# A change to a kernel

A Trainium2 kernel in raw Bass. Each change is traced through the code before it is run; then its result is given, and at the end why.

## The inputs

From the reference program:

~~~python
kernel_name = 'mk_hybrid_d1_jaxref_r4_d6ac92'
~~~

The reference program's inputs, by name, type and shape:

~~~text
L0_attn_a_x: float32 [8, 512, 256]
L0_attn_a_qk_w: float32 [256, 512]
L0_attn_a_qk_b: float32 [512]
L0_attn_a_lepe_w: float32 [3, 256, 256]
L0_attn_a_lepe_b: float32 [256]
L0_attn_b_ln1_w: float32 [256]
L0_attn_b_ln1_b: float32 [256]
L0_attn_b_ln2_w: float32 [256]
L0_attn_b_ln2_b: float32 [256]
L0_attn_b_time_decay: float32 [256]
L0_attn_b_time_first: float32 [256]
L0_attn_b_time_mix_k: float32 [1, 1, 256]
L0_attn_b_time_mix_v: float32 [1, 1, 256]
L0_attn_b_time_mix_r: float32 [1, 1, 256]
L0_attn_b_w_key: float32 [256, 256]
L0_attn_b_w_value: float32 [256, 256]
L0_attn_b_w_recept: float32 [256, 256]
L0_attn_b_w_output: float32 [256, 256]
L0_attn_b_f_time_mix_k: float32 [1, 1, 256]
L0_attn_b_f_time_mix_r: float32 [1, 1, 256]
L0_attn_b_f_w_key: float32 [256, 1024]
L0_attn_b_f_w_recept: float32 [256, 256]
L0_attn_b_f_w_value: float32 [1024, 256]
L0_ffn_gate_w: float32 [8, 256]
L0_ffn_w1: float32 [8, 256, 512]
L0_ffn_w2: float32 [8, 512, 256]
L0_ffn_w3: float32 [8, 256, 512]
~~~

## The kernel

This version passes the check below. Parts that the changes do not touch are left out, as marked.

~~~python
import concourse.bass as bass
from concourse import mybir
from contextlib import ExitStack
from dataclasses import dataclass, replace
F32 = mybir.dt.float32
F32R = mybir.dt.float32r
I32 = mybir.dt.int32
U32 = mybir.dt.uint32
ALU = mybir.AluOpType
ACT = mybir.ActivationFunctionType
AXX = mybir.AxisListType.X
P = 128
B, N, C = 8, 512, 256
TB = N // P
T = B * TB
KC = C // P
# ... lines 17 to 20 left out
TOPK = 2
NBLK = TOPK * B * N // P + EX - 1
# ... lines 23 to 32 left out
NX = 4
FRONT = 2
PIECE = KC * H
PIECES = 6
F = 4 * C
FCH = F // P
# ... lines 39 to 64 left out
def is_first(b):
    return isinstance(b, int) and b == 0
def is_last(b):
    return isinstance(b, int) and b == B - 1
def wait_count(engine, sem, value):
    if isinstance(value, int) and value <= 0:
        return
    engine.wait_ge(sem, value)
# ... lines 73 to 75 left out
class OwnSteps:
    def __init__(self, engine, sem, per_round):
        self.engine, self.sem, self.per_round = engine, sem, per_round
        self.base, self.k = 0, 0
    def round(self, r):
        assert self.k in (0, self.per_round), (self.k, self.per_round)
        self.base, self.k = r * self.per_round, 0
    def link(self, ins, passed=None):
        self.k += 1
        ins.then_inc(self.sem, 1)
        self.engine.wait_ge(self.sem, self.base + self.k)
        if passed is not None:
            self.engine.sem_inc(passed, 1)
# ... lines 89 to 100 left out
        last = nc.vector.max(tp[:, j, :], lg[:, j, :])
    own.link(last, passed["dve"])
    for j in range(TB):
        last = nc.vector.max_index(ti[:, j, :], tp[:, j, :], lg[:, j, :])
# ... lines 105 to 111 left out
        last = nc.scalar.activation(ex[:, j, :], lg[:, j, :], ACT.Exp, bias=top[:, j:j + 1], accum_out=total[:, j:j + 1])
# ... lines 113 to 115 left out
        last = nc.scalar.activation(xg[:, j, C:RW], ex[:, j, :], ACT.Copy, scale=total[:, j:j + 1])
# ... lines 117 to 121 left out
class Shelf:
    def __init__(self, flat):
        self.flat, self.at = flat, 0
    def take(self, shape, dt=F32):
# ... lines 126 to 128 left out
        part = self.flat[:, self.at:self.at + width]
        self.at += width
        if dt is not F32:
            part = part.bitcast(dt)
# ... lines 133 to 137 left out
def keep_busy(nc, out, stationary, moving, times):
    for _ in range(times):
        nc.tensor.matmul(out, stationary, moving, start=True, stop=True)
# ... lines 141 to 174 left out
        self.earlier, self.rank, self.chosen = s.take([P, EX, TE]), s.take([P, EX, TE]), s.take([P, TOPK, EX, TE])
# ... lines 176 to 190 left out
        self.before, self.all = early_bank[:, 0:cells], early_bank[:, cells:2 * cells]
# ... lines 192 to 206 left out
    for part in r.earlier_late:
# ... lines 208 to 225 left out
    own.link(nc.vector.scalar_tensor_tensor(out=r.rank, in0=r.base.unsqueeze(2).to_broadcast([P, EX, TE]), scalar=float(P),
                                            in1=r.rank, op0=ALU.mult, op1=ALU.add))
# ... lines 228 to 284 left out
        last = nc.scalar.activation(r.sent[n % depth][:, :, j, :], r.block_hot[n % len(r.block_hot)][:, :, j, :], ACT.Copy,
                                    scale=const.token[:, t:t + 1])
# ... lines 287 to 302 left out
    earlier, rank, chosen = r.earlier_late[n], r.rank_late[n], r.chosen_late[n]
# ... lines 304 to 317 left out
        own.link(nc.vector.scalar_tensor_tensor(out=r.offset, in0=r.base, scalar=float(P), in1=r.total, op0=ALU.mult, op1=ALU.add))
def final_places(nc, own, r, const):
# ... lines 320 to 326 left out
    own.link(nc.vector.scalar_tensor_tensor(out=r.scored, in0=r.moved, scalar=1.0, in1=r.home, op0=ALU.mult, op1=ALU.mult,
                                            accum_out=r.dest))
    nc.vector.tensor_scalar(r.spot, const.blocks[:], r.dest, const.lane_of[:, 0:1], ALU.subtract, ALU.is_equal).then_inc(r.spot_ready, 1)
# ... lines 330 to 367 left out
    both, before, everyone = (r.both_early, r.before, r.all) if n == 0 else (r.both_late[n - 1], r.before_late[n - 1], r.all_late[n - 1])
# ... lines 369 to 386 left out
def load_expert(sp, ring, w_split, n, piece, done):
    for half in range(2):
        part = slice(half * PIECE // 2, (half + 1) * PIECE // 2)
        sp.dma_start(ring[:, n % NS, piece, part].bitcast(F32), w_split[n, :, piece, part].bitcast(F32)).then_inc(done, 16)
# ... lines 391 to 435 left out
def phase_attention(nc, x_dram, qk_w, qk_b, lepe_w, lepe_b, gate_s, cos_t, sin_t,
# ... lines 437 to 444 left out
    with ExitStack() as ctx:
        def sb(name, shape, dt=F32):
            return ctx.enter_context(nc.sbuf_tensor(name, shape, dt))
        def sem(name):
            sems.append(nc.alloc_semaphore(name))
            return sems[-1]
# ... lines 451 to 502 left out
        x0_in, x_in, w_in, tab_in = sem("a_x0_in"), sem("a_x_in"), sem("a_w_in"), sem("a_tab_in")
# ... lines 504 to 534 left out
        def _(sp):
            xv = x_dram.rearrange("b (t p) c -> p (b t) c", p=P)
            sp.dma_start(x[:, 0:TB, :], xv[:, 0:TB, :]).then_inc(x0_in, 16)
# ... lines 538 to 540 left out
            sp.dma_start(x[:, TB:2 * TB, :], xv[:, TB:2 * TB, :]).then_inc(x1_in, 16)
# ... lines 542 to 551 left out
            sp.dma_start(x[:, 2 * TB:, :], xv[:, 2 * TB:, :]).then_inc(x_in, 16)
# ... lines 553 to 759 left out
        def _(dve):
# ... lines 761 to 802 left out
            nc.vector.tensor_tensor(lepe_lo.rearrange("p t k n -> p t (k n)"), lepe_raw,
                                    lepe_hi.rearrange("p t k n -> p t (k n)").bitcast(F32), ALU.subtract).then_inc(lepe_ready, 1)
# ... lines 805 to 808 left out
            def weight_low(b, n):
                dve.wait_ge(whi_ready, 3 * b + n + 1)
                nc.vector.tensor_tensor(wlo[n][:], wraw[n][:], whi[n][:].bitcast(F32), ALU.subtract).then_inc(wlo_ready, 1)
            def low_extra(n):
                dve.wait_ge(whi_x_ready, n + 1)
                nc.vector.tensor_tensor(wlo_x[:], wraw_x[:], whi_x[:].bitcast(F32), ALU.subtract).then_inc(wlo_x_ready, 1)
# ... lines 815 to 817 left out
            def softmax_end(b):
                dve.wait_ge(exp_done, b)
                nc.vector.reciprocal(total[:], total[:]).then_inc(total_ready, 1)
            low_extra(0)
            dve.wait_ge(written, 16 * len(tables))
            def period(b, par):
# ... lines 824 to 858 left out
                if has_second(b):
                    dve.wait_ge(x_in, 16)
# ... lines 861 to 928 left out
        def _(pe):
# ... lines 930 to 960 left out
            def period(b, par):
                pe.wait_ge(t_emptied, round_next(b - 1) + 1 if not is_first(b) else 1)
# ... lines 963 to 1020 left out
            def wait_warm(times):
                keep_busy(nc, q2[:], xnT_hi[1][:, 0, 1:P + 1], xnT_hi[1][:, 0, 1:N + 1], times)
# ... lines 1023 to 1038 left out
def over_blocks(engine, body):
    assert NBLK % 4 == 3
    for i in range(7):
        body(i, i % 4)
    with engine.Fori(7, NBLK - 7, 4) as i:
        for n in range(4):
            body(i + n, (3 + n) % 4)
    for i in range(NBLK - 4, NBLK):
        body(i, i % 4)
def phase_experts(nc, tag, normed_dram, x_dram, stored, w_split, const, bank, passed, ring, first_in, placed, gathered, tables, tables_known, handed=None):
# ... lines 1049 to 1051 left out
    with ExitStack() as ctx:
        def sb(name, shape, dt=F32):
            return ctx.enter_context(nc.sbuf_tensor(tag + name, shape, dt))
        def sem(name):
            return ctx.enter_context(nc.semaphore(tag + name))
# ... lines 1057 to 1063 left out
        xT_hi, xT_lo = ([sb(f"xT_{part}{i}", [P, KC * P], F32R) for i in range(2)] for part in ("hi", "lo"))
        g = [sb(f"g{i}", [P, H]) for i in range(2)]
        h = [sb(f"h{i}", [P, H]) for i in range(2)]
        hT_hi, hT_lo = ([sb(f"hT_{part}{i}", [P, HC, P], F32R) for i in range(2)] for part in ("hi", "lo"))
        y = [sb(f"y{i}", [P, C])[:] for i in range(NX)]
        add_token = [sb(f"add_token{i}", [P, 1], U32) for i in range(NX)]
# ... lines 1070 to 1080 left out
        def column(t, i):
            return t[:, bass.ds(i, 1)] if not isinstance(i, int) else t[:, i:i + 1]
# ... lines 1083 to 1104 left out
        def _(pool):
            def gather(i, q):
                if not (isinstance(i, int) and i < NX):
                    pool.wait_ge(row_used, i - NX + 1)
# ... lines 1109 to 1112 left out
            def add(i, q):
                wait_apart(pool, y_evac, i + 1, passed["pool"])
                if not is_first(i):
# ... lines 1116 to 1118 left out
            for i in range(1, NX - 1):
# ... lines 1120 to 1125 left out
            def step(i, q):
                if not (isinstance(i, int) and i > NBLK - NX):
                    gather(i + NX - 1, (q + NX - 1) % NX)
                if not is_first(i):
                    add(i - 1, (q - 1) % NX)
            over_blocks(pool, step)
            if handed is None:
                add(NBLK - 1, (NBLK - 1) % NX)
                pool.wait_ge(added, 16 * NBLK)
        @block.scalar
        def _(act):
# ... lines 1137 to 1140 left out
            def evacuate_y(i, q):
                act.wait_ge(y_done, downs(i + 1))
                to, token = y[q], add_token[q]
                if handed is not None and isinstance(i, int) and i == NBLK - 1:
                    to, token = y_last[:], add_last
                elif not (isinstance(i, int) and i < NX):
                    act.wait_ge(added, 16 * (i - NX + 1))
# ... lines 1148 to 1156 left out
            def step(i, q):
                par = q % 2
                if not (isinstance(i, int) and i < 2):
                    evacuate_y(i - 2, (q - 2) % NX)
# ... lines 1161 to 1163 left out
                if not is_first(i):
                    evacuate_h(i - 1, 1 - par)
                if is_first(i):
                    act.wait_ge(tables.made, 1)
                if not (isinstance(i, int) and i == NBLK - 1):
                    give_weights(i + 1)
            over_blocks(act, step)
            evacuate_y(NBLK - 2, (NBLK - 2) % NX)
            evacuate_h(NBLK - 1, 0)
            evacuate_y(NBLK - 1, (NBLK - 1) % NX)
        @block.vector
        def _(dve):
# ... lines 1176 to 1179 left out
            def evacuate_x(i, par):
# ... lines 1181 to 1184 left out
                nc.vector.tensor_tensor(xT_lo[par][:], xt_bank[:, 0:C], xT_hi[par][:].bitcast(F32), ALU.subtract).then_inc(xT_ready, 1)
            def row_scores(i, q):
                hot_here = expert_hot[:, i, :] if isinstance(i, int) else expert_hot[:, bass.ds(i, 1), :].rearrange("p a e -> p (a e)")
                last = nc.vector.scalar_tensor_tensor(out=scored[:], in0=xs[q][:, C:RW], scalar=1.0, in1=hot_here,
                                                      op0=ALU.mult, op1=ALU.mult, accum_out=score[q % 2][:])
                if not (isinstance(i, int) and i >= NBLK - NX):
                    last = nc.vector.tensor_copy(gather_token[q][:], column(row_token, i + NX))
                last.then_inc(row_used, 1)
            def low_h(i, par):
                dve.wait_ge(hT_hi_ready, i + 1)
                nc.vector.tensor_tensor(hT_lo[par][:].rearrange("p k t -> p (k t)"), th_bank[par][:],
                                        hT_hi[par][:].rearrange("p k t -> p (k t)").bitcast(F32), ALU.subtract).then_inc(hT_ready, 1)
# ... lines 1197 to 1205 left out
            def step(i, q):
                par = q % 2
                if not is_first(i):
                    low_h(i - 1, 1 - par)
                if not (isinstance(i, int) and i == NBLK - 1):
                    evacuate_x(i + 1, 1 - par)
                    row_scores(i + 1, (q + 1) % NX)
# ... lines 1213 to 1218 left out
            low_h(NBLK - 1, 0)
        @block.tensor
        def _(pe):
            pe.sem_inc(y_done, 1)
            pe.wait_ge(first_in, 32 * PIECES)
            keep_busy(nc, y_bank[:], const.ones[:], ring[:, 0, 0, 0:H], 2)
            def transpose_x(i, q):
                pe.wait_ge(loaded[q], 4 * (i - q) + 16)
                wait_count(pe, xT_ready, i)
                for k in range(KC):
                    last = nc.tensor.transpose(xt_bank[:, k * P:(k + 1) * P], xs[q][:, k * P:(k + 1) * P], const.ident[:])
                last.then_inc(xt_done, 1)
            def weights(slot, piece):
                if isinstance(slot, int):
# ... lines 1233 to 1238 left out
            def up(n, slot, par, out, done):
                for k in range(KC):
                    hi, lo = (t[par][:, k * P:(k + 1) * P] for t in (xT_hi, xT_lo))
                    w_hi, w_lo = (weights(slot, 2 * n + part)[:, k * H:(k + 1) * H] for part in range(2))
# ... lines 1243 to 1263 left out
            keep_busy(nc, y_bank[:], const.ones[:], ring[:, 0, 0, 0:H], 2)
            def step(i, q):
                par = q % 2
                pe.wait_ge(xT_ready, i + 1)
                pe.wait_ge(w_given, i + 1)
# ... lines 1269 to 1281 stand in the diff
                    pe.reg_load(next_reg, column(slot_at, i + 1))
                else:
                    down(i - 1, 1 - par, 0 if isinstance(i, int) and i == 1 else slot_of(1 - par))
                if not (isinstance(i, int) and i == NBLK - 1):
                    pe.reg_mov(slot_reg[1 - par], next_reg)
            over_blocks(pe, step)
            transpose_h(NBLK - 1, 0)
            down(NBLK - 1, 0, slot_of(0))
def phase_mix(nc, vec, w_key, w_value, w_recept, w_output, f_w_key, f_w_recept, f_w_value, gate_s,
              x_in, x_from, normed_dram, x_to, x, xg, stored, idx, const, bank, passed, ring, first_in, w_split, placed, gathered, handed, front_adds, tables_made):
    ident, neg_half = const.ident, const.neg_half
    tbk, xb_ = bank[0:2], bank[2:8]
    y_last, add_last, added = handed
    CAP = 60.0
    with ExitStack() as ctx:
        def sb(name, shape, dt=F32):
            return ctx.enter_context(nc.sbuf_tensor("b_" + name, shape, dt))
        def sem(name):
            return ctx.enter_context(nc.semaphore("b_" + name))
        over = overlaid(nc, [(f"b_over{i}", [P, KC * N], F32R) for i in range(13)])
        flat = {n: sb(n, [P, KC * N])[:] for n in ("xk", "xv", "xr", "k", "v", "sg", "d1", "d2", "dv", "num", "rho", "den", "gT", "dT")}
        flat.update({n: sb(n, [P, KC * (N + 1)])[:] for n in ("xnT", "eps", "al", "be")})
        wk_s, wv_s, wr_s, wo_s, wf_s = (sb(f"w{n}", [P, KC, C]) for n in "kvrof")
        fv_s = sb("fv", [P, FCH, C])
        fk_hi, fk_lo = sb("fk_hi", [P, KC, F], F32R), sb("fk_lo", [P, KC, F], F32R)
# ... lines 1307 to 1311 left out
        both, scales, shifts = sb("both", [P, TB, 2]), sb("scales", [P, T, 2]), sb("shifts", [P, T, 2])
        xn = sb("xn", [P, TB, C])
        xk, xv, xr = (Shelf(flat[n]).take([P, KC, N]) for n in ("xk", "xv", "xr"))
        k, v, sg = (Shelf(flat[n]).take([P, KC, N]) for n in ("k", "v", "sg"))
        den, rho, d1, d2, dT = (Shelf(flat[n]).take([P, KC, N]) for n in ("den", "rho", "d1", "d2", "dT"))
        dv, num, gT = (Shelf(flat[n]).take([P, KC, N]) for n in ("dv", "num", "gT"))
        xnT, eps, al, be = (Shelf(flat[n]).take([P, KC, N + 1]) for n in ("xnT", "eps", "al", "be"))
# ... lines 1319 to 1321 left out
        hT, fs = sb("hT", [P, FCH, N]), sb("fs", [P, 2, N])
        blocks = shelve_tables([hT[:, 4 + 2 * i:6 + 2 * i, :].rearrange("p m n -> p (m n)") for i in range(2)], tables_made)
        fk_raw = hT[:, 0:KC * F // N, :].rearrange("p (k a) n -> p k (a n)", k=KC)
# ... lines 1325 to 1334 left out
        fk_hi_ready, fk_lo_ready, halved = sem("fk_hi_ready"), sem("fk_lo_ready"), sem("halved")
        xfk_hi_ready, xfk_lo_ready = sem("xfk_hi_ready"), sem("xfk_lo_ready")
        var_ready, rstd_ready = sem("var_ready"), sem("rstd_ready")
        var2_ready, rstd2_ready, varg_ready, rstdg_ready = sem("var2_ready"), sem("rstd2_ready"), sem("varg_ready"), sem("rstdg_ready")
# ... lines 1339 to 1345 stand in the diff
                                                            sem("xg_ready"))
        route = Route(flat["xnT"], flat["eps"], flat["al"], over[12][:], [o[:] for o in over[0:6]],
                      [flat["be"], xn[:].rearrange("p t c -> p (t c)"), flat["dT"]], [o[:] for o in over[6:12]],
                      (xb_[5], xb_[5], xb_[0]), placed, ((TE, T - CH), (T - CH, T)), (), sem)
        block = ctx.enter_context(nc.Block(no_gpsimd_drain=True))
        def static(b, value):
            return isinstance(b, int) and b == value
        def round_xn(b):
            return b if isinstance(b, int) and b < 2 else 3 if static(b, 2) else 4 * b - 7
        def round_xn2(b):
            return 2 if static(b, 0) else 4 * b - 1 if static(b, B - 1) else 4 * b
        def round_gate(b):
            return 4 * b + 2 if static(b, B - 1) else 4 * b + 4 if static(b, B - 2) else 4 * b + 5 if static(b, B - 3) else 4 * b + 6
        def has_next(b, n):
            return not (isinstance(b, int) and b + n >= B)
        def has_before(b, n):
            return not (isinstance(b, int) and b < n)
# ... lines 1363 to 1370 left out
        def _(sp):
            def load_weight(dst, src, done):
                sp.dma_start(dst, src.rearrange("(k p) n -> p k n", p=P)).then_inc(done, 16)
            sp.wait_ge(added, sp.value_load(front_adds[0:1, 0:1], min_val=16, max_val=16 * NBLK))
            for b in range(FRONT):
                sp.dma_start(sequence_tiles(x, b), token_rows(x_from, b)).then_inc(x_in[b], 16)
            for dst, src in ((wk_s[:], w_key), (wv_s[:], w_value), (wr_s[:], w_recept)):
                load_weight(dst, src, w_time_in)
            load_weight(fk_raw, f_w_key, fk_in)
            sp.wait_ge(added, 16 * NBLK)
            for b in range(FRONT, B):
                sp.dma_start(sequence_tiles(x, b), token_rows(x_from, b)).then_inc(x_in[2], 16)
# ... lines 1383 to 1403 left out
        def _(act):
# ... lines 1405 to 1433 left out
            def evacuate_xn(b):
                wait_count(act, mix_ready, 3 * b)
                evacuate_norm(xnT, "ln1_w", "ln1_b", round_xn(b))
            def evacuate_xn2(b):
                wait_count(act, mix2_ready, 2 * b)
                evacuate_norm(xn2T, "ln2_w", "ln2_b", round_xn2(b))
            def evacuate(b, n, dst, src):
                act.wait_ge(kvr_done, 6 * b + n + 1)
                f, scale = (ACT.Tanh, 0.5) if dst is sg else (ACT.Copy, 1.0)
                nc.scalar.activation(dst[:, n % 2, :], xb_[src][:], f, scale=scale).then_inc(kvr_evac, 1)
            def evacuate_k(b):
                wait_count(act, g_ready, b)
                evacuate(b, 0, k, 4)
                evacuate(b, 1, k, 5)
            def evacuate_v(b):
                evacuate(b, 2, v, 2)
                evacuate(b, 3, v, 3)
            def evacuate_r(b):
                evacuate(b, 4, sg, 0)
                evacuate(b, 5, sg, 1)
            def gaps_of_step(b):
                act.wait_ge(rho_ready, b + 1)
                act.wait_ge(prep, 5)
                for i in range(KC):
                    last = nc.scalar.activation(d2[:, i, :], rho[:, i, :], ACT.Relu, scale=-1.0, bias=ngap[:, i:i + 1])
                last.then_inc(expd, 1)
                for i in range(KC):
                    last = nc.scalar.activation(d1[:, i, :], rho[:, i, :], ACT.Relu, bias=gap[:, i:i + 1])
                last.then_inc(expd, 1)
            def weights_of_step(b):
                act.wait_ge(expd, 6 * b + 1)
                nc.scalar.activation(d2[:], d2[:], ACT.Exp, scale=-1.0).then_inc(expd, 1)
                act.wait_ge(expd, 6 * b + 2)
                nc.scalar.activation(d1[:], d1[:], ACT.Exp, scale=-1.0).then_inc(expd, 1)
            def weight_of_first(b):
                act.wait_ge(expd, 6 * b + 2)
                nc.scalar.activation(rho[:], rho[:], ACT.Relu, scale=-1.0, bias=cap[:]).then_inc(expd, 1)
                act.wait_ge(expd, 6 * b + 5)
                nc.scalar.activation(rho[:], rho[:], ACT.Exp, scale=-1.0, bias=cap[:]).then_inc(expd, 1)
            def high_key(b):
                act.wait_ge(mix2_ready, 2 * b + 1)
                nc.scalar.activation(xfk_hi[:], xfk[:], ACT.Copy).then_inc(xfk_hi_ready, 1)
            def hidden(b):
                wait_count(act, vk_done, 2 * b)
                for m in range(FCH):
                    act.wait_ge(fk_done, FCH * b + m + 1)
                    nc.scalar.activation(hT[:, m, :], xb_[m % 4][:], ACT.Relu).then_inc(h_relu, 1)
                    act.wait_ge(h_relu, FCH * b + m + 1)
                    nc.scalar.activation(hT[:, m, :], hT[:, m, :], ACT.Square).then_inc(h_ready, 1)
            def receptance(b):
                wait_count(act, x3_ready, 2 * b)
                for h in range(2):
                    act.wait_ge(fr_done, 2 * b + h + 1)
                    nc.scalar.activation(fs[:, h, :], xb_[4 + h][:], ACT.Tanh, scale=0.5).then_inc(fs_ready, 1)
# ... lines 1488 to 1504 left out
            evacuate_xn(0)
            norm(1)
            act.wait_ge(prep, 5)
            act.wait_ge(fk_in, 16)
# ... lines 1509 to 1519 stand in the diff
            act.wait_ge(w_in, 48)
            nc.scalar.activation(wo_s[:], wo_s[:], ACT.Copy, scale=0.5).then_inc(halved, 1)
            nc.scalar.activation(fv_s[:], fv_s[:], ACT.Copy, scale=0.5).then_inc(halved, 1)
            def period(b):
                if has_before(b, 2):
# ... lines 1525 to 1545 stand in the diff
                    row_finish(b - 2)
                if has_next(b, 2):
                    norm(b + 2)
                hidden(b)
                if has_next(b, 2):
# ... lines 1551 to 1554 left out
                if has_next(b, 1):
                    carry(b + 1)
                if static(b, B - 1):
# ... lines 1558 to 1577 left out
        def _(pool):
# ... lines 1579 to 1600 left out
            def add_channel(b, h):
# ... lines 1602 to 1604 left out
                xt = x[:, first:first + 2, :] if isinstance(b, int) else x[:, bass.ds(first, 2), :]
                nc.gpsimd.tensor_tensor(xt, xt, fs[:, h, :].rearrange("p (t c) -> p t c", c=C), ALU.add).then_inc(x3_ready, 1)
            pool.wait_ge(added, 16 * (NBLK - 1))
            nc.gpsimd.indirect_dma_start(x_from[:], bass.IndirectOffsetOnAxis(ap=add_last[:], axis=0), y_last[:], None,
                                         compute_op=ALU.add).then_inc(added, 16)
            rstd_in(0)
            nc.gpsimd.memset(cap[:], CAP).then_inc(prep, 1)
# ... lines 1612 to 1623 stand in the diff
                    rstd_in(b + 2)
                if has_before(b, 1):
                    add_channel(b - 1, 1)
                    rstd(mvg, shiftg, own_c, varg_ready, rstdg_ready, b - 1)
                if has_next(b, 1):
                    wait_apart(pool, num_ready, b + 2, passed["pool"])
# ... lines 1630 to 1635 left out
        def _(dve):
            f, m_, m2, e_, r_, w_, g_, s_ = (OwnSteps(dve, sm, n) for sm, n in (
# ... lines 1638 to 1646 left out
            def begin(b):
                f.round(b)
                statistics(lambda j: tile_of(x, b, j), bn, mv, f, var_ready)
            def mixes(own, src, outs, b, done):
                own.round(b)
                own.link(nc.vector.tensor_tensor(dT[:], src[:, :, 1:N + 1], src[:, :, 0:N], ALU.subtract))
                mixed(src, outs, b, done, 0)
            def mixed(src, outs, b, done, first):
                for n, (dst, m) in enumerate(outs, first):
                    if src is xnT:
                        wait_count(dve, kvr_done, 6 * b - 4 + 2 * n)
                    for i in range(KC):
                        last = nc.vector.scalar_tensor_tensor(out=dst[:, i, :], in0=dT[:, i, :], scalar=vec[m][:, i:i + 1],
                                                              in1=src[:, i, 0:N], op0=ALU.mult, op1=ALU.add)
                    last.then_inc(done, 1)
            def mix_time_key(b):
                dve.wait_ge(t_emptied, round_xn(b) + 1)
                mixes(m_, xnT, ((xk, "time_mix_k"),), b, mix_ready)
            def mix_time_rest(b):
                mixed(xnT, ((xv, "time_mix_v"), (xr, "time_mix_r")), b, mix_ready, 1)
            def mix_time(b):
                mix_time_key(b)
                mix_time_rest(b)
# ... lines 1670 to 1672 left out
            def low_key(b):
                dve.wait_ge(xfk_hi_ready, b + 1)
                nc.vector.tensor_tensor(xfk_lo[:], xfk[:], xfk_hi[:].bitcast(F32), ALU.subtract).then_inc(xfk_lo_ready, 1)
            def exponents(b):
                e_.round(b)
                for i in range(KC):
                    dve.wait_ge(kvr_evac, 6 * b + i + 1)
# ... lines 1680 to 1682 left out
                for i in range(KC):
                    last = nc.vector.scalar_tensor_tensor(out=rho[:, i, :], in0=k[:, i, :], scalar=vec["time_first"][:, i:i + 1],
                                                          in1=eps[:, i, 0:N], op0=ALU.add, op1=ALU.subtract)
                last.then_inc(rho_ready, 1)
            def decayed_value(b):
                r_.round(b)
                dve.wait_ge(kvr_evac, 6 * b + 4)
                dve.wait_ge(expd, 6 * b + 3)
                r_.link(nc.vector.tensor_tensor(dv[:], d2[:], v[:], ALU.mult))
                dve.wait_ge(expd, 6 * b + 4)
            def denominator(b):
                for i in range(KC):
                    last = nc.vector.tensor_tensor_scan(be[:, i, 1:N + 1], d1[:, i, :], d2[:, i, :], 0.0, ALU.mult, ALU.add)
                dve.wait_ge(expd, 6 * b + 6)
                nc.vector.tensor_tensor(num[:], rho[:], v[:], ALU.mult)
                r_.link(last)
                nc.vector.tensor_tensor(den[:], rho[:], be[:, :, 0:N], ALU.add)
            def numerator(b):
                for i in range(KC):
                    last = nc.vector.tensor_tensor_scan(al[:, i, 1:N + 1], d1[:, i, :], dv[:, i, :], 0.0, ALU.mult, ALU.add)
                r_.link(last)
                r_.link(nc.vector.tensor_tensor(num[:], num[:], al[:, :, 0:N], ALU.add))
            def quotient(b):
                dve.wait_ge(kvr_evac, 6 * b + 6)
                r_.link(nc.vector.scalar_tensor_tensor(out=num[:], in0=sg[:], scalar=1.0, in1=num[:], op0=ALU.add, op1=ALU.mult))
                dve.sem_inc(num_ready, 1)
# ... lines 1709 to 1715 stand in the diff
                r_.link(last)
# ... lines 1717 to 1727 stand in the diff
                dve.wait_ge(a_ready, b + 1)
                for h in range(2):
# ... lines 1730 to 1735 stand in the diff
                g_.round(b)
                dve.wait_ge(x3_ready, 2 * b + 2)
                statistics(lambda j: tile_of(x, b, j), bng, mvg, g_, varg_ready)
            def softmax_begin(b):
                s_.round(b)
                wait_apart(dve, t_emptied, round_gate(b) + 2, passed["dve"])
                top_experts(nc, s_, lg, tp, ti, passed, top_ready)
            def softmax_end(b):
                dve.wait_ge(exp_done, b + 1)
                nc.vector.reciprocal(total[:], total[:]).then_inc(total_ready, 1)
            def finish(b, h):
                dve.wait_ge(fs_ready, 2 * b + h + 1)
                dve.wait_ge(vk_done, 2 * b + h + 1)
                nc.vector.scalar_tensor_tensor(out=fs[:, h, :], in0=fs[:, h, :], scalar=1.0, in1=xb_[2 + h][:],
                                               op0=ALU.add, op1=ALU.mult).then_inc(sum_ready, 1)
            nc.vector.memset(xnT[:, :, 0:1], 0.0)
            nc.vector.memset(xn2T[:, :, 0:1], 0.0)
            nc.vector.memset(eps[:, :, 0:1], EPS_INIT)
            nc.vector.memset(al[:, :, 0:1], 0.0)
            nc.vector.memset(be[:, :, 0:1], 0.0)
            dve.wait_ge(x_in[0], 16)
            begin(0)
            dve.wait_ge(prep, 2)
            nc.vector.tensor_scalar(ndecay[:], decay[:], -1.0, None, ALU.mult).then_inc(prep, 1)
            nc.vector.tensor_tensor(gap[:], decay[:], vec["time_first"], ALU.subtract).then_inc(prep, 1)
            nc.vector.tensor_tensor(ngap[:], vec["time_first"], decay[:], ALU.subtract).then_inc(prep, 1)
            dve.wait_ge(prep, 5)
            dve.wait_ge(x_in[1], 16)
            dve.wait_ge(rstd_ready, 1)
            begin(1)
# ... lines 1766 to 1785 stand in the diff
                    softmax_end(b - 2)
                if static(b, B - 1):
# ... lines 1788 to 1793 stand in the diff
                if has_next(b, 1):
                    decayed_value(b + 1)
                if has_next(b, 1):
                    denominator(b + 1)
# ... lines 1798 to 1800 left out
                if has_next(b, 1):
                    quotient(b + 1)
                if has_next(b, 2):
                    mix_time(b + 2)
                if static(b, B - 1):
# ... lines 1806 to 1808 left out
                    positions(nc, placing, route, slice(0, TE))
# ... lines 1810 to 1830 left out
            g_.round(B - 1)
# ... lines 1832 to 1851 left out
        def _(pe):
# ... lines 1853 to 1866 left out
            def project(b, n, w, src, banks):
                pe.wait_ge(mix_ready, 3 * b + n + 1)
                for c in range(KC):
                    for i in range(KC):
                        last = nc.tensor.matmul(xb_[banks[c]][:], w[:, i, c * P:(c + 1) * P], src[:, i, :],
                                                start=(i == 0), stop=(i == KC - 1))
                    last.then_inc(kvr_done, 1)
            def project_k(b):
                wait_count(pe, fs_ready, 2 * b - 2)
                project(b, 0, wk_s, xk, (4, 5))
            def project_v(b):
                wait_count(pe, sum_ready, 2 * b - 3)
                wait_count(pe, h_relu, FCH * (b - 1))
                project(b, 1, wv_s, xv, (2, 3))
            def project_r(b):
# ... lines 1882 to 1893 stand in the diff
                for j in range(TB):
                    for i in range(KC):
                        last = nc.tensor.matmul(tbk[0][:, j * EX:(j + 1) * EX], xgT[:, i, j * P:(j + 1) * P], gate_s[:, i, :],
                                                start=(i == 0), stop=(i == KC - 1))
# ... lines 1898 to 1901 left out
            def value_tile(out, src, j):
                for i in range(FCH):
                    last = nc.tensor.matmul(out[:, j * C:(j + 1) * C], src(i, j), fv_s[:, i, :], start=(i == 0), stop=(i == FCH - 1))
                return last
            def value_product(b, h):
                if h == 1:
                    if has_next(b, 2):
                        pe.wait_ge(kvr_evac, 6 * b + 16)
                    pe.wait_ge(h_relu, FCH * b + FCH)
                pe.wait_ge(h_ready, FCH * b + FCH)
                if static(b, B - 1) and h == 0:
                    value_tile(xb_[2], cut(hT, 0), 0)
                    gate_transposes(b - 1)
                    value_tile(xb_[2], cut(hT, 0), 1).then_inc(vk_done, 1)
                    gate_products(b - 1)
                else:
                    token_product(xb_[2 + h], cut(hT, h), fv_s, FCH).then_inc(vk_done, 1)
            def key_products(b):
                pe.wait_ge(xfk_hi_ready, b + 1)
                if has_next(b, 1):
                    pe.wait_ge(kvr_evac, 6 * b + 12)
                else:
                    pe.wait_ge(xb_ready, 2 * b + 2)
                if static(b, 0):
                    pe.wait_ge(fk_lo_ready, 1)
                def key_product(m, w, src, start, stop):
                    for i in range(KC):
                        last = nc.tensor.matmul(xb_[m % 4][:], w[:, i, m * P:(m + 1) * P], src[:, i, :],
                                                start=(start and i == 0), stop=(stop and i == KC - 1))
                    return last
                for m in range(4):
                    if m == 2:
                        wait_count(pe, sum_ready, 2 * b - 1)
                    if m == 3:
# ... lines 1936 to 1941 stand in the diff
                        pe.wait_ge(h_relu, FCH * b + m - 3)
                        key_product(m, fk_hi, xfk_hi, True, False)
                        key_product(m, fk_lo, xfk_hi, False, False)
                    key_product(m, fk_hi, xfk_lo, False, True).then_inc(fk_done, 1)
            def with_rows(times):
                keep_busy(nc, xb_[0][:], ident[:], x[:, 0:2, :].rearrange("p t c -> p (t c)"), times)
            pe.wait_ge(x_in[0], 16)
# ... lines 1949 to 1952 left out
            pe.wait_ge(t_emptied, 1)
            with_rows(2)
            project_k(0)
            pe.wait_ge(xn_ready, 2)
# ... lines 1957 to 1971 stand in the diff
                transposes(xn2, round_xn2(b))
                if has_before(b, 1):
                    value_product(b - 1, 1)
                if static(b, B - 1):
                    count_choices(nc, pe, route, const, 0)
                key_products(b)
                if has_next(b, 2):
# ... lines 1979 to 1982 left out
                if has_next(b, 1):
                    pe.wait_ge(kvr_evac, 6 * b + 8)
                if static(b, B - 1):
                    pe.wait_ge(route.counts_read, 1)
                for h in range(2):
                    token_product(xb_[4 + h], cut(xfr, h), wf_s, KC).then_inc(fr_done, 1)
                if static(b, 0):
                    pe.wait_ge(halved, 2)
                value_product(b, 0)
                if static(b, B - 1):
                    value_product(b, 1)
                if has_before(b, 1) and has_next(b, 1):
                    gate_transposes(b - 1)
                if has_next(b, 1):
                    time_product(b + 1)
                if has_before(b, 1) and has_next(b, 1):
# ... lines 1999 to 2005 left out
            keep_busy(nc, xb_[4][:], fk_hi[:, 0, 0:P], fk_hi[:, 0, 0:N], 8)
            gate_transposes(B - 1)
            keep_busy(nc, xb_[4][:], fk_hi[:, 0, 0:P], fk_hi[:, 0, 0:N], 4)
# ... lines 2009 to 2011 left out
            keep_busy(nc, xb_[4][:], fk_hi[:, 0, 0:P], fk_hi[:, 0, 0:N], 12)
            place_tokens(nc, pe, route, GROUPS - 1)
            keep_busy(nc, xb_[4][:], fk_hi[:, 0, 0:P], fk_hi[:, 0, 0:N], 2)
            order_tokens(nc, pe, route)
    return blocks
VECTORS = ("ln1_w", "ln1_b", "ln2_w", "ln2_b", "time_decay", "time_first", "time_mix_k", "time_mix_v", "time_mix_r",
           "f_time_mix_k", "f_time_mix_r")
def build(nc, x_in, qk_w, qk_b, lepe_w, lepe_b, w_key, w_value, w_recept, w_output, f_w_key, f_w_recept, f_w_value,
# ... lines 2020 to 2023 left out
    with ExitStack() as ctx:
# ... lines 2025 to 2031 left out
        xs = [sb(f"xs{i}", [P, RW]) for i in range(NX)]
        gather_token = [sb(f"gather_token{i}", [P, 1], U32) for i in range(NX)]
# ... lines 2034 to 2037 left out
            before=sb("before", [P, P], F32R), expert_id=sb("expert_id", [P, EX, T]), lane=sb("lane", [P, P]),
# ... lines 2039 to 2044 left out
        bank = [ctx.enter_context(nc.psum_tensor(f"bank{i}", [P, N], F32)) for i in range(8)]
# ... lines 2046 to 2049 left out
        gathered = [Gathered(xs=xs, token=gather_token, token_ready=ctx.enter_context(nc.semaphore(f"token_ready{i}")),
                             loaded=[ctx.enter_context(nc.semaphore(f"rows_loaded{i}_{n}")) for n in range(NX)]) for i in range(2)]
        tables_made = [ctx.enter_context(nc.semaphore(f"tables_made{i}")) for i in range(2)]
        blocks = phase_attention(nc, x_in, qk_w, qk_b, lepe_w, lepe_b, gate_s, cos_t, sin_t, (w1, w2, w3), w_split, normed, x_mid, x, xg,
# ... lines 2054 to 2087 left out
~~~

## The check

Each version is built for the chip and then run in the instruction-level simulator with its race detector on. The run must end, and the outputs must be finite and agree with the reference within bounds. A version can fail by a data race, a semaphore race, a deadlock, NaN or inf, wrong values, a read of memory that it has not written, or a refusal by the build. The simulator fills memory that was never written with NaN and refuses most reads of bytes that still belong to an earlier tile. The race detector takes semaphore waits and drains, with what follows from them, as order. Queue order serves between TensorE's matmuls and transposes, except in the row-tile case below; on another engine it does not order a compute instruction's write after an earlier compute instruction's read, whatever the distance. It also counts as data races, when nothing orders them, two engines on one PSUM bank and 32-partition quadrant, reads included; two matmuls from different row tiles of one tiling mode into one bank and quadrant; and two Pool instructions in which different Q7 cores both read or both write the same 16 partitions, the cores being counted from each operand's start partition. A wait on an engine's compute instruction covers its earlier compute instructions. Most reads of SBUF or PSUM bytes last written under another tensor's name are refused, padding included.

## Change 1, to the kernel above

~~~diff
--- before.py
+++ after.py
@@ -1269,13 +1269,15 @@
                 wait_count(pe, silu_done, i - 1)
                 slot = 0 if is_first(i) else slot_of(par)
                 up(0, slot, par, a_bank[par], a_done)
+                if is_first(i):
+                    transpose_x(i + 1, (q + 1) % NX)
                 if not is_first(i):
                     transpose_h(i - 1, 1 - par)
                 if not (isinstance(i, int) and (i == 0 or i == NBLK - 1)):
                     pe.reg_load(next_reg, column(slot_at, i + 1))
                 wait_count(pe, h_ready, i - 1)
                 up(1, slot, par, b_bank[par], b_done)
-                if not (isinstance(i, int) and i == NBLK - 1):
+                if not (isinstance(i, int) and (i == 0 or i == NBLK - 1)):
                     transpose_x(i + 1, (q + 1) % NX)
                 if is_first(i):
                     pe.wait_ge(tables.made, 1)
@@ -1339,7 +1341,7 @@
         xn_ready, t_filled, t_emptied, mix_ready = sem("xn_ready"), sem("t_filled"), sem("t_emptied"), sem("mix_ready")
         kvr_done, kvr_evac, rho_ready, expd = sem("kvr_done"), sem("kvr_evac"), sem("rho_ready"), sem("expd")
         own_num, sg_raised, fk_in = sem("own_num"), sem("sg_raised"), sem("fk_in")
-        num_ready, g_ready = sem("num_ready"), sem("g_ready")
+        num_ready, g_ready, g_half = sem("num_ready"), sem("g_ready"), sem("g_half")
         wo_done, xb_ready, xn2_ready, mix2_ready = sem("wo_done"), sem("xb_ready"), sem("xn2_ready"), sem("mix2_ready")
         fk_done, h_relu, h_ready, fr_done = sem("fk_done"), sem("h_relu"), sem("h_ready"), sem("fr_done")
         fs_ready, vk_done, sum_ready, x3_ready, xg_ready = (sem("fs_ready"), sem("vk_done"), sem("sum_ready"), sem("x3_ready"),
@@ -1509,11 +1511,12 @@
             nc.scalar.activation(fk_hi[:], fk_raw, ACT.Copy).then_inc(fk_hi_ready, 1)
             evacuate_k(0)
             evacuate_xn(1)
-            evacuate_v(0)
+            evacuate(0, 2, v, 2)
             gaps_of_step(0)
             weights_of_step(0)
+            evacuate(0, 3, v, 3)
+            weight_of_first(0)
             evacuate_r(0)
-            weight_of_first(0)
             act.wait_ge(kvr_evac, 6)
             nc.scalar.activation(sg[:], sg[:], ACT.Identity, bias=1.0).then_inc(sg_raised, 1)
             carry(0)
@@ -1525,21 +1528,28 @@
                     gate_logits(b - 2)
                 if has_next(b, 1):
                     evacuate_k(b + 1)
+                if static(b, 0):
+                    evacuate_v(b + 1)
                 norm2(b)
                 if has_before(b, 2):
                     row_exp(b - 2)
-                if has_next(b, 1):
+                if static(b, 0):
+                    evacuate_r(b + 1)
+                    evacuate_xn2(b)
+                elif has_next(b, 1):
                     evacuate_v(b + 1)
-                if static(b, 0):
-                    evacuate_xn2(b)
                 if has_next(b, 1):
                     gaps_of_step(b + 1)
-                if not static(b, 0):
+                if static(b, 0):
+                    high_key(b)
+                else:
                     evacuate_xn2(b)
                 if has_next(b, 1):
                     weights_of_step(b + 1)
-                    evacuate_r(b + 1)
-                high_key(b)
+                    if not static(b, 0):
+                        evacuate_r(b + 1)
+                if not static(b, 0):
+                    high_key(b)
                 if has_next(b, 1):
                     weight_of_first(b + 1)
                 if has_before(b, 2):
@@ -1612,12 +1622,13 @@
             rstd_in(1)
             pool.wait_ge(num_ready, 1)
             pool.wait_ge(sg_raised, 1)
-            for i in range(KC):
-                nc.gpsimd.tensor_tensor(num[:, i, :], rho[:, i, :], v[:, i, :], ALU.mult).then_inc(own_num, 1)
-                pool.wait_ge(own_num, 3 * i + 1)
-                nc.gpsimd.tensor_tensor(num[:, i, :], num[:, i, :], al[:, i, 0:N], ALU.add).then_inc(own_num, 1)
-                pool.wait_ge(own_num, 3 * i + 2)
-                nc.gpsimd.tensor_tensor(num[:, i, :], num[:, i, :], sg[:, i, :], ALU.mult).then_inc(own_num, 1)
+            for h in range(2):
+                half = slice(h * N // 2, (h + 1) * N // 2)
+                nc.gpsimd.tensor_tensor(num[:, :, half], rho[:, :, half], v[:, :, half], ALU.mult).then_inc(own_num, 1)
+                pool.wait_ge(own_num, 3 * h + 1)
+                nc.gpsimd.tensor_tensor(num[:, :, half], num[:, :, half], al[:, :, half], ALU.add).then_inc(own_num, 1)
+                pool.wait_ge(own_num, 3 * h + 2)
+                nc.gpsimd.tensor_tensor(num[:, :, half], num[:, :, half], sg[:, :, half], ALU.mult).then_inc(own_num, 1)
             def period(b):
                 rstd(mv2, shift2, own_2, var2_ready, rstd2_ready, b)
                 if has_next(b, 2):
@@ -1709,7 +1720,12 @@
                 r_.link(nc.vector.reciprocal(den[:], den[:]))
                 nc.vector.tensor_tensor(gT[:], num[:], den[:], ALU.mult).then_inc(g_ready, 1)
             def first_quotient():
+                r_.round(0)
+                dve.wait_ge(expd, 3)
                 for i in range(KC):
+                    dve.wait_ge(kvr_evac, 3 + i)
+                    r_.link(nc.vector.tensor_tensor(dv[:, i, :], d2[:, i, :], v[:, i, :], ALU.mult))
+                    dve.wait_ge(expd, 4)
                     nc.vector.tensor_tensor_scan(al[:, i, 1:N + 1], d1[:, i, :], dv[:, i, :], 0.0, ALU.mult, ALU.add)
                 for i in range(KC):
                     last = nc.vector.tensor_tensor_scan(be[:, i, 1:N + 1], d1[:, i, :], d2[:, i, :], 0.0, ALU.mult, ALU.add)
@@ -1717,11 +1733,12 @@
                 dve.wait_ge(expd, 6)
                 r_.link(nc.vector.tensor_tensor(den[:], rho[:], be[:, :, 0:N], ALU.add))
                 dve.sem_inc(num_ready, 1)
-                r_.link(nc.vector.reciprocal(den[:], den[:]))
-                for i in range(KC):
-                    dve.wait_ge(own_num, 3 * i + 3)
-                    last = nc.vector.tensor_tensor(gT[:, i, :], num[:, i, :], den[:, i, :], ALU.mult)
-                last.then_inc(g_ready, 1)
+                for h in range(2):
+                    half = slice(h * N // 2, (h + 1) * N // 2)
+                    r_.link(nc.vector.reciprocal(den[:, :, half], den[:, :, half]))
+                    dve.wait_ge(own_num, 3 * h + 3)
+                    nc.vector.tensor_tensor(gT[:, :, half], num[:, :, half], den[:, :, half],
+                                            ALU.mult).then_inc(g_ready if h else g_half, 1)
                 r_.pad()
             def time_output(b):
                 w_.round(b)
@@ -1730,6 +1747,8 @@
                     dve.wait_ge(wo_done, 2 * b + h + 1)
                     t = xb[:, 2 * h:2 * h + 2, :].rearrange("p t c -> p (t c)")
                     nc.vector.tensor_tensor(t, t, xb_[h][:], ALU.add).then_inc(xb_ready, 1)
+                    if static(b, 0) and h == 0:
+                        mixed(xnT, ((xv, "time_mix_v"),), 1, mix_ready, 1)
                 dve.wait_ge(xb_ready, 2 * b + 2)
                 statistics(lambda j: xb[:, j, :], bn2, mv2, w_, var2_ready)
             def route_statistics(b):
@@ -1766,20 +1785,22 @@
             mix_time(0)
             exponents(0)
             mix_time_key(1)
-            dve.wait_ge(fk_hi_ready, 1)
-            nc.vector.tensor_tensor(fk_lo[:], fk_raw, fk_hi[:].bitcast(F32), ALU.subtract).then_inc(fk_lo_ready, 1)
-            decayed_value(0)
             first_quotient()
-            mix_time_rest(1)
-            dve.wait_ge(x_in[2], 16 * (B - 2))
+            def low_weights(h):
+                part = slice(h * F // 2, (h + 1) * F // 2)
+                dve.wait_ge(fk_hi_ready, 1)
+                nc.vector.tensor_tensor(fk_lo[:, :, part], fk_raw[:, :, part], fk_hi[:, :, part].bitcast(F32),
+                                        ALU.subtract).then_inc(fk_lo_ready, 1)
             def period(b):
                 time_output(b)
                 if has_before(b, 2):
                     softmax_begin(b - 2)
                 if static(b, 0):
-                    begin(b + 2)
+                    mixed(xnT, ((xr, "time_mix_r"),), 1, mix_ready, 2)
                 if has_next(b, 1):
                     exponents(b + 1)
+                if static(b, 0):
+                    low_weights(0)
                 if has_next(b, 2) and not static(b, 0):
                     begin(b + 2)
                 if has_before(b, 2):
@@ -1788,6 +1809,10 @@
                     dve.wait_ge(top_taken, B - 2)
                     early_choices(nc, placing, route, idx, const)
                 mix_channel(b)
+                if static(b, 0):
+                    low_weights(1)
+                    dve.wait_ge(x_in[2], 16 * (B - 2))
+                    begin(b + 2)
                 low_key(b)
                 if has_before(b, 1):
                     finish(b - 1, 1)
@@ -1882,12 +1907,16 @@
                 wait_count(pe, xb_ready, 2 * b)
                 project(b, 2, wr_s, xr, (0, 1))
             def time_product(b):
-                pe.wait_ge(g_ready, b + 1)
-                wait_count(pe, h_relu, FCH * b)
                 if static(b, 0):
                     pe.wait_ge(kvr_evac, 6)
                     pe.wait_ge(halved, 1)
+                    pe.wait_ge(g_half, 1)
+                else:
+                    pe.wait_ge(g_ready, b + 1)
+                    wait_count(pe, h_relu, FCH * b)
                 for h in range(2):
+                    if static(b, 0) and h:
+                        pe.wait_ge(g_ready, 1)
                     token_product(xb_[h], cut(gT, h), wo_s, KC).then_inc(wo_done, 1)
             def gate_products(b):
                 pe.wait_ge(t_emptied, round_gate(b) + 1)
@@ -1936,6 +1965,8 @@
                         wait_count(pe, sum_ready, 2 * b)
                     key_product(m, fk_hi, xfk_hi, True, False)
                     key_product(m, fk_lo, xfk_hi, False, False)
+                if static(b, 0):
+                    pe.wait_ge(fk_lo_ready, 2)
                 pe.wait_ge(xfk_lo_ready, b + 1)
                 for m in range(FCH):
                     if m >= 4:
@@ -1957,15 +1988,17 @@
             transposes(xn, 1)
             project_v(0)
             project_r(0)
+            project_k(1)
             pe.wait_ge(w_in, 48)
             pe.wait_ge(kvr_evac, 6)
             pe.wait_ge(fk_hi_ready, 1)
             pe.wait_ge(num_ready, 1)
-            keep_busy(nc, xb_[4][:], fk_hi[:, 0, 0:P], fk_hi[:, 0, 0:N], 16)
+            keep_busy(nc, xb_[4][:], fk_hi[:, 0, 0:P], fk_hi[:, 0, 0:N], 13)
             time_product(0)
             def period(b):
                 if has_next(b, 1):
-                    project_k(b + 1)
+                    if not static(b, 0):
+                        project_k(b + 1)
                     project_v(b + 1)
                     project_r(b + 1)
                 pe.wait_ge(xn2_ready, b + 1)
~~~

### Trace

1. The diff, hunk by hunk.
- Experts PE `step`: for i = 0, `transpose_x(1)` moves from after `up(1)` to after `up(0)`; it touches `xt_bank`, `loaded[1]`, `xT_ready`.
- Mix semaphores: adds `g_half`.
- ACT prologue: `evacuate_v(0)` is split around gaps and weights, and `weight_of_first(0)` goes before `evacuate_r(0)`.
- ACT `period(0)`: `evacuate_v(1)`, `evacuate_r(1)` and `high_key(0)` move earlier.
- Pool: `num` is built per token half instead of per channel chunk; `own_num` stays at 3 per part.
- DVE `first_quotient`: takes in `dv` per chunk, with reciprocal and `gT` by halves and `g_half`/`g_ready`.
- DVE `time_output`, prologue and `period(0)`: `xv`, `xr` mixing, `fk_lo` by halves, `begin(2)` and its `x_in[2]` wait are relocated.
- PE: `time_product(0)` waits on `g_half`, then `g_ready`; `key_products(0)` gets a second `fk_lo_ready` wait.
- PE prologue: `project_k(1)` moves before `keep_busy(nc, xb_[4][:], ...)`, now 13 times, and `time_product(0)`.

2. Experts, i = 0. Is `xt_bank` free for `transpose_x(1)`? It does `pe.wait_ge(loaded[q], 4 * (i - q) + 16)`, i.e. 16 on `loaded[1]`, and `wait_count(pe, xT_ready, 1)`. The step began with `pe.wait_ge(xT_ready, 1)`, and that increment rides on the DVE subtraction that reads `xt_bank[:, 0:C]`. The bank is released. The transpose writes only that bank, and the last step still skips it. The gather of row 1 was also waited for before `tables.made` in the old order, so no new wait on that semaphore precedes it.

3. ACT prologue counts. `evacuate_k(0)` gives `kvr_evac` 1, 2; `evacuate(0, 2)` gives 3; `evacuate(0, 3)` gives 4; `evacuate_r(0)` gives 5, 6. `expd`: gaps give 1, 2, weights 3, 4, `weight_of_first` 5, 6. DVE waits for `expd` 3, then `kvr_evac` 3 + i = 3, 4, then `expd` 4, then 6. Each value names the intended producer: d2 exponential at 3, d1 at 4, rho at 6.

4. `r_` steps. An ordinary round links dv, be scan, al scan, num add, the sg product and the reciprocal: 6. The new first round links dv twice, the be scan, den, and reciprocal twice: 6. `r_.pad()` has nothing to add; its body is left out. The al scan is not linked, but the be scan after it is, and a wait covers earlier instructions. Then `num_ready` releases Pool.

5. Pool halves. h = 0 covers columns 0:256 and h = 1 covers 256:512. `al[:, :, half]` equals the old `al[:, i, 0:N]` taken by halves. Waits are 1, 2 for h = 0 and 4, 5 for h = 1; DVE waits 3 and 6. `sg` is covered by `sg_raised`, `v` and `rho` through `num_ready`. All operands are SBUF, which GpSimd may touch. `gT` half 0 precedes `g_half`, half 1 precedes `g_ready`; `token_product(xb_[h], cut(gT, h), ...)` takes tokens by halves, though the body of `cut` is left out.

6. PE prologue, the moved `project_k(1)`. It runs `project(1, 0, wk_s, xk, (4, 5))`. First question: are banks `xb_[4]`, `xb_[5]` drained of block 0's k? `pe.wait_ge(mix_ready, 4)` is met by `mix_time_key(1)`, which on DVE follows `exponents(0)`, which waits for `kvr_evac` 1 and 2. Drained. The matmuls leave k(1)'s two chunks in `xb_[4]` and `xb_[5]`, raising `kvr_done` to 7 and 8.

7. Second question: who touches `xb_[4]` before k(1) is read? The next PE lines are four waits, the last `pe.wait_ge(num_ready, 1)`, and then `keep_busy(nc, xb_[4][:], fk_hi[:, 0, 0:P], fk_hi[:, 0, 0:N], 13)`. Its body is `nc.tensor.matmul(out, stationary, moving, start=True, stop=True)`: 512 columns, all 128 partitions, the whole bank. With `start=True` the data is overwritten, as the Trainium skill's PSUM page states for `first_mm`. So chunk 0 of k(1) is replaced by fk_hi products unless it was already read.

8. When does ACT read it? `evacuate_k(1)` does `wait_count(act, g_ready, 1)` and then `act.wait_ge(kvr_done, 7)` before reading `xb_[4]`. `g_ready` reaches 1 only on the h = 1 `gT` product of `first_quotient`, which is after `dve.sem_inc(num_ready, 1)`. Nothing makes PE hold its warm matmuls until ACT has read. The last wait in front of them is `num_ready`, which is raised before the read may even start.

9. Could ACT's read at least be ordered after `keep_busy`? The warm matmuls raise no semaphore; the next PE increment is `wo_done` in `time_product(0)`. ACT between `halved` and `evacuate_k(1)` shows only the `fv_s` scaling, and in `period(0)` `evacuate_k(1)` comes first, since `gate_logits` needs b ≥ 2. `carry(0)`, whose body is left out, stands before the `halved` increments that `time_product(0)` itself needs, so it cannot wait for `wo_done`. `g_ready` is produced by DVE from Pool's `own_num` and its own reciprocals, with no PE event after `keep_busy`. `kvr_done` 7 covers only matmuls up to chunk 0 of `project_k(1)`. Hence the 13 PE writes and the ACT read of `xb_[4]`, same bank and all four quadrants, are unordered. The Trainium skill's PSUM page also counts a TensorE write against a ScalarE read there as a collision.

10. Remaining places. `evacuate_v(1)` needs `mix_ready` 5, given by the `xv` mix after `wo_done` 1; `project_r(1)` needs `xb_ready` 2 and `mix_ready` 6, both given on DVE before `exponents(1)`'s successors. ACT reaches `kvr_evac` 12 without `high_key`, so `key_products(0)` is not stuck.

11. `fk_lo` halves: the first key products use `fk_hi`/`fk_lo` columns m*P for m = 0..3, i.e. 0:512 of F = 1024, which is `low_weights(0)`; m ≥ 4 follows `fk_lo_ready` 2. ACT overwrites `fk_raw` in `hT` only after `fk_done` 1, behind that second wait. `dT` still holds block 1's difference until `mix_channel(0)`, after the `xr` mix. These hold together.

12. Weighing. The one fault is the scratch bank of `keep_busy` landing on the live k(1) in `xb_[4]`. It exists on every schedule as an unordered PE write and ACT read. It also spoils the values of k(1), since the overwrite may begin before the read is allowed, but the race detector meets the pair while the program runs, ahead of the output comparison. The forecast is a data race on PSUM bank `xb_[4]`.

Verdict before the run: it fails with a data race (chance of passing: 4 in 100).

### Result

The version failed with a data race.

~~~text
PsumBankConflict: PSUM bank conflict (core 0): Activation READ(bank6) and the earlier PE WRITE(bank6) both use PSUM bank 6, partitions 0-31, and nothing orders them: the earlier instruction is PE instruction #3490 and engine Activation is only synchronized with PE instructions through #3475.
Prior Instruction I-8912 :  PE Matmult out=[dt.float32@bank6_set:[[512, 128], [1, 512]]] in=[dt.float32r@b_fk_hi_set:[[2048, 128], [1, 512]], dt.float32r@b_fk_hi_set:[[2048, 128], [1, 128]]] start_tensor_calc=True stop_tensor_calc=True tile_size=(128, 128) tile_position=(0, 0) 
Current Instruction I-6915 : ACT Activation wait:S[b_kvr_done]>=7 out=[dt.float32@b_k_set:[[1024, 128], [1, 512]]] in=[dt.float32@bank6_set:[[512, 128], [1, 512]], 0, 1, 0] func=ActivationFunctionType.Copy  update:S[b_kvr_evac]++1
~~~

## Trying a fix

Steps 7 to 9 of the trace found it: bank6 is `xb_[4]`. The 13 warm matmuls (PE #3490 is one) overwrite k(1)'s chunk 0, while I-6915's `b_kvr_done` >= 7 covers PE only through #3475. Scratch needs a drained bank: `xb_[0]`, released by PE's `kvr_evac` 6.

~~~diff
--- before.py
+++ after.py
@@ -1994,5 +1994,5 @@
             pe.wait_ge(fk_hi_ready, 1)
             pe.wait_ge(num_ready, 1)
-            keep_busy(nc, xb_[4][:], fk_hi[:, 0, 0:P], fk_hi[:, 0, 0:N], 13)
+            keep_busy(nc, xb_[0][:], fk_hi[:, 0, 0:P], fk_hi[:, 0, 0:N], 13)
             time_product(0)
             def period(b):
~~~

`xb_[0]` holds block 0's receptance chunk, whose ACT read is covered by PE's `kvr_evac` 6 wait before the warm matmuls. `time_product(0)` then overwrites the bank in PE queue order, and DVE reads it only after `wo_done` 1. k(1) stays intact in `xb_[4]`. No count or space changes. The remaining risk is a second fault in the reordered prologue or `period(0)`, including its left-out lines; the printed waits were found consistent. Chance of passing: 87 in 100.

The patched version passed the check.

The pass confirms that no reported fault was hidden behind the bank conflict; the patched version was not run on a chip. This is a cure: the warm matmuls write `xb_[0]`, whose last reader PE has already waited for, and `time_product(0)` refills it in PE queue order. It adds no wait and gives up no part of the change. By the printed lines `xb_[2]`, drained by the same `kvr_evac` 6, would likewise serve. No hunk was tested alone.

## Why change 1 failed

The rule, in the check and in the Trainium skill's PSUM page, is that two engines on one bank and quadrant need an order between them. In the passing kernel `project_k(1)` stood in `period(0)`, after `keep_busy`; the wait for `kvr_done` 7 therefore covered the warm matmuls too, and they overwrote only the already evacuated k(0).

A chip could be harmed: a collision error by that page, or k(1) overwritten by products of `fk_hi` (not run).

The trace in hindsight. Steps 6 to 9 decided it. Steps 4 and 5 rested on the left-out bodies of `pad` and `cut`; step 9 needed only the place of `carry(0)` before the `halved` increments, not its body. The patched version's pass settles for the checker the doubts on `r_` counts, Pool halves and `fk_lo` halves.

To carry over. When a matmul group is moved ahead of scratch matmuls on the same engine, check that the scratch bank is not the one now holding the group's unread result: a semaphore raised before the scratch writes does not order the reader against them.
